# First full raw-Bass DLRM tower: indirect gathers, three CIN layers with hi/lo float32r splitting, a software pipeline over 16 batch blocks on five engines, and the top MLP

A Trainium2 kernel in raw Bass, reviewed for correctness before it was run.

## The reference

~~~python
import numpy as np
import jax
import jax.numpy as jnp
def _softmax(x, axis=-1):
    return jax.nn.softmax(x, axis=axis)
def _gelu(x):
    return jax.nn.gelu(x, approximate=True)
def _silu(x):
    return jax.nn.silu(x)
def _sigmoid(x):
    return jax.nn.sigmoid(x)
def _layernorm(x, axis=-1, eps=1e-05):
    m = jnp.mean(x, axis=axis, keepdims=True)
    v = jnp.var(x, axis=axis, keepdims=True)
    return (x - m) / jnp.sqrt(v + eps)
def _scatter_add(tgt, idx, src, axis=0):
    return tgt.at[idx].add(src)
def _segment_sum(src, seg, n):
    return jax.ops.segment_sum(src, seg, n)
kernel_name = 'mk_dlrm_tower_d1_rec_r8_5718ca'
def setup_inputs(seed: int=0):
    np.random.seed(seed)
    _w = jnp.asarray
    def _rec_inputs():
        import jax
        import jax.numpy as jnp
        _tk = jax.random.key(seed)
        dense_ctx = jax.random.normal(jax.random.fold_in(_tk, 190), (512, 16), jnp.float32)
        ids = jnp.stack([jax.random.randint(jax.random.fold_in(_tk, 200 + f), (512,), 0, v, jnp.int32) for f, v in enumerate([125000, 1000, 125000, 125000, 125000, 125000, 1250, 1250, 12500, 1250, 1000, 12500, 125000, 125000, 1000, 1250, 12500, 1000, 125000, 12500, 125000, 125000, 125000, 125000, 1000, 125000, 1000, 12500, 125000, 12500, 1250, 1250, 1000, 1250, 1250, 12500, 1250, 12500, 1250])], axis=1)
        tbl_0 = 0.05 * jax.random.normal(jax.random.fold_in(_tk, 500 + 0), (125000, 16), jnp.float32)
        tbl_1 = 0.05 * jax.random.normal(jax.random.fold_in(_tk, 500 + 1), (1000, 16), jnp.float32)
        tbl_2 = 0.05 * jax.random.normal(jax.random.fold_in(_tk, 500 + 2), (125000, 16), jnp.float32)
        tbl_3 = 0.05 * jax.random.normal(jax.random.fold_in(_tk, 500 + 3), (125000, 16), jnp.float32)
        tbl_4 = 0.05 * jax.random.normal(jax.random.fold_in(_tk, 500 + 4), (125000, 16), jnp.float32)
        tbl_5 = 0.05 * jax.random.normal(jax.random.fold_in(_tk, 500 + 5), (125000, 16), jnp.float32)
        tbl_6 = 0.05 * jax.random.normal(jax.random.fold_in(_tk, 500 + 6), (1250, 16), jnp.float32)
        tbl_7 = 0.05 * jax.random.normal(jax.random.fold_in(_tk, 500 + 7), (1250, 16), jnp.float32)
        tbl_8 = 0.05 * jax.random.normal(jax.random.fold_in(_tk, 500 + 8), (12500, 16), jnp.float32)
        tbl_9 = 0.05 * jax.random.normal(jax.random.fold_in(_tk, 500 + 9), (1250, 16), jnp.float32)
        tbl_10 = 0.05 * jax.random.normal(jax.random.fold_in(_tk, 500 + 10), (1000, 16), jnp.float32)
        tbl_11 = 0.05 * jax.random.normal(jax.random.fold_in(_tk, 500 + 11), (12500, 16), jnp.float32)
        tbl_12 = 0.05 * jax.random.normal(jax.random.fold_in(_tk, 500 + 12), (125000, 16), jnp.float32)
        tbl_13 = 0.05 * jax.random.normal(jax.random.fold_in(_tk, 500 + 13), (125000, 16), jnp.float32)
        tbl_14 = 0.05 * jax.random.normal(jax.random.fold_in(_tk, 500 + 14), (1000, 16), jnp.float32)
        tbl_15 = 0.05 * jax.random.normal(jax.random.fold_in(_tk, 500 + 15), (1250, 16), jnp.float32)
        tbl_16 = 0.05 * jax.random.normal(jax.random.fold_in(_tk, 500 + 16), (12500, 16), jnp.float32)
        tbl_17 = 0.05 * jax.random.normal(jax.random.fold_in(_tk, 500 + 17), (1000, 16), jnp.float32)
        tbl_18 = 0.05 * jax.random.normal(jax.random.fold_in(_tk, 500 + 18), (125000, 16), jnp.float32)
        tbl_19 = 0.05 * jax.random.normal(jax.random.fold_in(_tk, 500 + 19), (12500, 16), jnp.float32)
        tbl_20 = 0.05 * jax.random.normal(jax.random.fold_in(_tk, 500 + 20), (125000, 16), jnp.float32)
        tbl_21 = 0.05 * jax.random.normal(jax.random.fold_in(_tk, 500 + 21), (125000, 16), jnp.float32)
        tbl_22 = 0.05 * jax.random.normal(jax.random.fold_in(_tk, 500 + 22), (125000, 16), jnp.float32)
        tbl_23 = 0.05 * jax.random.normal(jax.random.fold_in(_tk, 500 + 23), (125000, 16), jnp.float32)
        tbl_24 = 0.05 * jax.random.normal(jax.random.fold_in(_tk, 500 + 24), (1000, 16), jnp.float32)
        tbl_25 = 0.05 * jax.random.normal(jax.random.fold_in(_tk, 500 + 25), (125000, 16), jnp.float32)
        tbl_26 = 0.05 * jax.random.normal(jax.random.fold_in(_tk, 500 + 26), (1000, 16), jnp.float32)
        tbl_27 = 0.05 * jax.random.normal(jax.random.fold_in(_tk, 500 + 27), (12500, 16), jnp.float32)
        tbl_28 = 0.05 * jax.random.normal(jax.random.fold_in(_tk, 500 + 28), (125000, 16), jnp.float32)
        tbl_29 = 0.05 * jax.random.normal(jax.random.fold_in(_tk, 500 + 29), (12500, 16), jnp.float32)
        tbl_30 = 0.05 * jax.random.normal(jax.random.fold_in(_tk, 500 + 30), (1250, 16), jnp.float32)
        tbl_31 = 0.05 * jax.random.normal(jax.random.fold_in(_tk, 500 + 31), (1250, 16), jnp.float32)
        tbl_32 = 0.05 * jax.random.normal(jax.random.fold_in(_tk, 500 + 32), (1000, 16), jnp.float32)
        tbl_33 = 0.05 * jax.random.normal(jax.random.fold_in(_tk, 500 + 33), (1250, 16), jnp.float32)
        tbl_34 = 0.05 * jax.random.normal(jax.random.fold_in(_tk, 500 + 34), (1250, 16), jnp.float32)
        tbl_35 = 0.05 * jax.random.normal(jax.random.fold_in(_tk, 500 + 35), (12500, 16), jnp.float32)
        tbl_36 = 0.05 * jax.random.normal(jax.random.fold_in(_tk, 500 + 36), (1250, 16), jnp.float32)
        tbl_37 = 0.05 * jax.random.normal(jax.random.fold_in(_tk, 500 + 37), (12500, 16), jnp.float32)
        tbl_38 = 0.05 * jax.random.normal(jax.random.fold_in(_tk, 500 + 38), (1250, 16), jnp.float32)
        _rk = jax.random.fold_in(_tk, 7)
        W_top1 = 0.05 * jax.random.normal(jax.random.fold_in(_tk, 801), (400, 512), jnp.float32)
        W_top2 = 0.0441942 * jax.random.normal(jax.random.fold_in(_tk, 802), (512, 256), jnp.float32)
        W_top3 = 0.0625 * jax.random.normal(jax.random.fold_in(_tk, 803), (256, 1), jnp.float32)
        b_top1 = jnp.zeros((512,), jnp.float32)
        b_top2 = jnp.zeros((256,), jnp.float32)
        return (dense_ctx, ids, tbl_0, tbl_1, tbl_2, tbl_3, tbl_4, tbl_5, tbl_6, tbl_7, tbl_8, tbl_9, tbl_10, tbl_11, tbl_12, tbl_13, tbl_14, tbl_15, tbl_16, tbl_17, tbl_18, tbl_19, tbl_20, tbl_21, tbl_22, tbl_23, tbl_24, tbl_25, tbl_26, tbl_27, tbl_28, tbl_29, tbl_30, tbl_31, tbl_32, tbl_33, tbl_34, tbl_35, tbl_36, tbl_37, tbl_38, W_top1, b_top1, W_top2, b_top2, W_top3)
    dense_ctx, ids, tbl_0, tbl_1, tbl_2, tbl_3, tbl_4, tbl_5, tbl_6, tbl_7, tbl_8, tbl_9, tbl_10, tbl_11, tbl_12, tbl_13, tbl_14, tbl_15, tbl_16, tbl_17, tbl_18, tbl_19, tbl_20, tbl_21, tbl_22, tbl_23, tbl_24, tbl_25, tbl_26, tbl_27, tbl_28, tbl_29, tbl_30, tbl_31, tbl_32, tbl_33, tbl_34, tbl_35, tbl_36, tbl_37, tbl_38, W_top1, b_top1, W_top2, b_top2, W_top3 = _rec_inputs()
    def _L0_rec_setup():
        import jax, jax.numpy as jnp
        import numpy as np
        B, F0, D = (512, 39, 16)
        CIN = [128, 128, 128]
        def _cin_layer(X0, Xi, W, b):
            H = W.shape[0]
            F0_, Fi = (X0.shape[1], Xi.shape[1])
            Wr = W.reshape(H, F0_, Fi)
            return jnp.einsum('hjk,bjd,bkd->bhd', Wr, X0, Xi) + b[None, :, None]
        key = jax.random.key(seed)
        ks = jax.random.split(key, 4)
        x = jax.random.normal(ks[0], (B, F0, D), dtype=jnp.float32)
        fields = [F0] + CIN
        inp = {'embedded_features': x}
        for i in range(len(CIN)):
            cin = F0 * fields[i]
            cout = fields[i + 1]
            kw = jax.random.fold_in(ks[1], i)
            inp[f'W{i}'] = jax.random.normal(kw, (cout, cin), dtype=jnp.float32) / np.sqrt(cin)
            inp[f'b{i}'] = jnp.zeros((cout,), dtype=jnp.float32)
        return inp
    _L0_rec_all = _L0_rec_setup()
    _L0_rec_in = {k: v for k, v in _L0_rec_all.items() if k in ('W0', 'b0', 'W1', 'b1', 'W2', 'b2')}
    del _L0_rec_all
    return {'dense_ctx': dense_ctx, 'ids': ids, 'tbl_0': tbl_0, 'tbl_1': tbl_1, 'tbl_2': tbl_2, 'tbl_3': tbl_3, 'tbl_4': tbl_4, 'tbl_5': tbl_5, 'tbl_6': tbl_6, 'tbl_7': tbl_7, 'tbl_8': tbl_8, 'tbl_9': tbl_9, 'tbl_10': tbl_10, 'tbl_11': tbl_11, 'tbl_12': tbl_12, 'tbl_13': tbl_13, 'tbl_14': tbl_14, 'tbl_15': tbl_15, 'tbl_16': tbl_16, 'tbl_17': tbl_17, 'tbl_18': tbl_18, 'tbl_19': tbl_19, 'tbl_20': tbl_20, 'tbl_21': tbl_21, 'tbl_22': tbl_22, 'tbl_23': tbl_23, 'tbl_24': tbl_24, 'tbl_25': tbl_25, 'tbl_26': tbl_26, 'tbl_27': tbl_27, 'tbl_28': tbl_28, 'tbl_29': tbl_29, 'tbl_30': tbl_30, 'tbl_31': tbl_31, 'tbl_32': tbl_32, 'tbl_33': tbl_33, 'tbl_34': tbl_34, 'tbl_35': tbl_35, 'tbl_36': tbl_36, 'tbl_37': tbl_37, 'tbl_38': tbl_38, 'W_top1': W_top1, 'b_top1': b_top1, 'W_top2': W_top2, 'b_top2': b_top2, 'W_top3': W_top3, 'L0_rec_W0': _L0_rec_in['W0'], 'L0_rec_b0': _L0_rec_in['b0'], 'L0_rec_W1': _L0_rec_in['W1'], 'L0_rec_b1': _L0_rec_in['b1'], 'L0_rec_W2': _L0_rec_in['W2'], 'L0_rec_b2': _L0_rec_in['b2']}
def reference(dense_ctx, ids, tbl_0, tbl_1, tbl_2, tbl_3, tbl_4, tbl_5, tbl_6, tbl_7, tbl_8, tbl_9, tbl_10, tbl_11, tbl_12, tbl_13, tbl_14, tbl_15, tbl_16, tbl_17, tbl_18, tbl_19, tbl_20, tbl_21, tbl_22, tbl_23, tbl_24, tbl_25, tbl_26, tbl_27, tbl_28, tbl_29, tbl_30, tbl_31, tbl_32, tbl_33, tbl_34, tbl_35, tbl_36, tbl_37, tbl_38, W_top1, b_top1, W_top2, b_top2, W_top3, L0_rec_W0, L0_rec_b0, L0_rec_W1, L0_rec_b1, L0_rec_W2, L0_rec_b2):
    import jax
    import jax.numpy as jnp
    def _L0_rec_ref(embedded_features, W0, b0, W1, b1, W2, b2):
        import jax, jax.numpy as jnp
        import numpy as np
        B, F0, D = (512, 39, 16)
        CIN = [128, 128, 128]
        def _cin_layer(X0, Xi, W, b):
            H = W.shape[0]
            F0_, Fi = (X0.shape[1], Xi.shape[1])
            Wr = W.reshape(H, F0_, Fi)
            return jnp.einsum('hjk,bjd,bkd->bhd', Wr, X0, Xi) + b[None, :, None]
        X0 = embedded_features
        Ws = [(W0, b0), (W1, b1), (W2, b2)]
        Xi = X0
        res = []
        for W, b in Ws:
            Xi = _cin_layer(X0, Xi, W, b)
            res.append(Xi.sum(axis=2))
        return jnp.concatenate(res, axis=1)
    e = jnp.stack([tbl_0[ids[:, 0]], tbl_1[ids[:, 1]], tbl_2[ids[:, 2]], tbl_3[ids[:, 3]], tbl_4[ids[:, 4]], tbl_5[ids[:, 5]], tbl_6[ids[:, 6]], tbl_7[ids[:, 7]], tbl_8[ids[:, 8]], tbl_9[ids[:, 9]], tbl_10[ids[:, 10]], tbl_11[ids[:, 11]], tbl_12[ids[:, 12]], tbl_13[ids[:, 13]], tbl_14[ids[:, 14]], tbl_15[ids[:, 15]], tbl_16[ids[:, 16]], tbl_17[ids[:, 17]], tbl_18[ids[:, 18]], tbl_19[ids[:, 19]], tbl_20[ids[:, 20]], tbl_21[ids[:, 21]], tbl_22[ids[:, 22]], tbl_23[ids[:, 23]], tbl_24[ids[:, 24]], tbl_25[ids[:, 25]], tbl_26[ids[:, 26]], tbl_27[ids[:, 27]], tbl_28[ids[:, 28]], tbl_29[ids[:, 29]], tbl_30[ids[:, 30]], tbl_31[ids[:, 31]], tbl_32[ids[:, 32]], tbl_33[ids[:, 33]], tbl_34[ids[:, 34]], tbl_35[ids[:, 35]], tbl_36[ids[:, 36]], tbl_37[ids[:, 37]], tbl_38[ids[:, 38]]], axis=1)
    z = _L0_rec_ref(e, L0_rec_W0, L0_rec_b0, L0_rec_W1, L0_rec_b1, L0_rec_W2, L0_rec_b2)
    z = z.reshape(z.shape[0], -1)
    h = jnp.concatenate([z, dense_ctx], axis=1)
    h = jnp.maximum(h @ W_top1 + b_top1, 0.0)
    h = jnp.maximum(h @ W_top2 + b_top2, 0.0)
    y = h @ W_top3
    return y
_drawn_inputs = setup_inputs
def setup_inputs(seed=0):
    import zlib
    import numpy as np
    out = dict(_drawn_inputs(seed))
    spreads = {'b_top1': (0.0, 0.1),
     'b_top2': (0.0, 0.1),
     'L0_rec_b0': (0.0, 0.1),
     'L0_rec_b1': (0.0, 0.1),
     'L0_rec_b2': (0.0, 0.1)}
    factors = {'tbl_0': 8.0,
     'tbl_1': 5.783,
     'tbl_2': 5.268,
     'tbl_3': 7.325,
     'tbl_4': 8.0,
     'tbl_5': 8.0,
     'tbl_6': 8.0,
     'tbl_7': 6.969,
     'tbl_8': 8.0,
     'tbl_9': 8.0,
     'tbl_10': 8.0,
     'tbl_11': 6.264,
     'tbl_12': 8.0,
     'tbl_13': 8.0,
     'tbl_14': 4.346,
     'tbl_15': 5.815,
     'tbl_16': 8.0,
     'tbl_17': 8.0,
     'tbl_18': 8.0,
     'tbl_19': 5.996,
     'tbl_20': 7.152,
     'tbl_21': 8.0,
     'tbl_22': 8.0,
     'tbl_23': 8.0,
     'tbl_24': 8.0,
     'tbl_25': 7.407,
     'tbl_26': 5.749,
     'tbl_27': 8.0,
     'tbl_28': 8.0,
     'tbl_29': 8.0,
     'tbl_30': 6.908,
     'tbl_31': 5.989,
     'tbl_32': 8.0,
     'tbl_33': 6.941,
     'tbl_34': 8.0,
     'tbl_35': 6.936,
     'tbl_36': 8.0,
     'tbl_37': 6.768,
     'tbl_38': 8.0,
     'L0_rec_W0': 3.231}
    for name, (base, spread) in spreads.items():
        noise = np.random.default_rng([zlib.crc32(name.encode()), seed]).standard_normal(out[name].shape)
        drawn = base * np.exp(spread * noise) if base else spread * noise
        out[name] = jnp.asarray(drawn.astype(out[name].dtype))
    for name, factor in factors.items():
        out[name] = (out[name] * factor).astype(out[name].dtype)
    return out
~~~

## The kernel

A first version; none has passed the check yet.

The kernel gathers 39 embeddings per sample and runs the batch in 16 blocks of 32 samples. Layer 0 folds W0 into 20 symmetric diagonals. Layer 1 uses three float32r matmuls on hi/lo parts, followed by a weighted field sum shared by VectorE, ScalarE and GpSimd. Layer 2 is reduced to one product with `g2`, whose extra ones column also yields the layer-1 pooled sum. Each step prepares the next block while it finishes the present one, ordered by hand-counted semaphores, and SBUF is reused in early, middle and late phases.

~~~python
from contextlib import ExitStack
import numpy as np
import concourse.bass as bass
from concourse import mybir
ALU = mybir.AluOpType
ACT = mybir.ActivationFunctionType
AX_X = mybir.AxisListType.X
F32 = mybir.dt.float32
F32R = mybir.dt.float32r
I32 = mybir.dt.int32
P = 128
B, F, D = 512, 39, 16
H = 128
NDELTA = (F + 1) // 2
PER_CHUNK = 3
PAIR_CHUNKS = -(-NDELTA // PER_CHUNK)
PAIRS = PER_CHUNK * F
LO = 64
XROWS = LO + F
BLOCK_B = 32
NBLOCKS = B // BLOCK_B
COLS = BLOCK_B * D
TILE_B = P // D
TILES = COLS // P
BTILES = B // P
FE = F + 1
JC = 4
CHUNKS = -(-F // JC)
SLOTS = TILES * CHUNKS
VBANKS = 4
FIELDS = [list(range(c * JC, min(c * JC + JC, F))) for c in range(CHUNKS)]
ACT_CHUNKS = [1, 4, 6, 9]
DVE_CHUNKS = [c for c in range(CHUNKS) if c not in ACT_CHUNKS]
STT_TILE = sum(len(FIELDS[c]) for c in DVE_CHUNKS) + 1
MUL_TILE = sum(len(FIELDS[c]) for c in ACT_CHUNKS)
NSUM = len(ACT_CHUNKS)
POOL_TILE = NSUM + 2
POOL_BLOCK = TILES * (1 + POOL_TILE)
SIDE = 3 + PAIR_CHUNKS
S_SPLIT, S_TURN, S_TURNED, S_REP, S_REPPED = 0, 4, 5, 7, 9
S_PAIR, S_QUAD, S_L0 = 10, 11, 13
S_X1 = 33
X1_PARTS = [(0, COLS - P), (COLS - P, COLS)]
LAG_G2, LAG_G2E = 5, 7
NBIAS = 11
GATHERED_FIRST = F + 15
def bass_dlrm(nc, ids, tables, dense, w_top1, b_top1, w_top2, b_top2, w_top3,
              w0, b0, w1, b1, w2, b2, ident_c, sel_c, mask_c, y):
    ctx = ExitStack()
    with ctx:
        def sb(name, shape, dt=F32, stack=ctx):
            return stack.enter_context(nc.sbuf_tensor(name, shape, dt))
        def sem(name):
            return ctx.enter_context(nc.semaphore(name))
        early = ExitStack()
        w0_raw = sb("w0_raw", [P, F * F], F32, early)
        w0_sym = sb("w0_sym", [P, NDELTA, F], F32, early)
        w1_raw = sb("w1_raw", [P, F * H], F32, early)
        w2_raw = sb("w2_raw", [P, F * H], F32, early)
        sel_raw = sb("sel_raw", [XROWS, (PAIR_CHUNKS + 1) * PAIRS + FE], F32, early)
        dense_raw = sb("dense_raw", [P, BTILES, D], F32, early)
        early.close()
        g2 = sb("g2", [P, FE, B])
        middle = ExitStack()
        w1_hi = sb("w1_hi", [P, F * H], F32R, middle)
        w1_lo = sb("w1_lo", [P, F * H], F32R, middle)
        middle.close()
        late = ExitStack()
        wt1 = sb("wt1", [P, 3, 512], F32, late)
        wt1_dense = sb("wt1_dense", [D, 512], F32, late)
        wt2 = sb("wt2", [P, 4, 256], F32, late)
        h1 = sb("h1", [P, 4, B], F32, late)
        h2 = sb("h2", [P, 2, B], F32, late)
        z3 = sb("z3", [P, B], F32, late)
        y_row = sb("y_row", [1, B], F32, late)
        late.close()
        middle_again = sb("w1_place", [P, 2 * F * H])
        del middle_again
        ids_sb = sb("ids_sb", [P, BTILES, F], I32)
        emb = sb("emb", [P, BTILES, F * D])
        emb_block = sb("emb_block", [BLOCK_B, F * D])
        emb_parts = sb("emb_parts", [BLOCK_B, D, XROWS], F32R)
        ident = sb("ident", [P, P])
        ident_r = sb("ident_r", [BLOCK_B, BLOCK_B], F32R)
        mask = sb("mask", [P, TILE_B])
        sel = sb("sel", [XROWS, (PAIR_CHUNKS + 1) * PAIRS + FE], F32R)
        w0_t = sb("w0_t", [PAIRS, PAIR_CHUNKS, H])
        w2_t = sb("w2_t", [P, F * H])
        x0 = sb("x0", [XROWS, COLS], F32R)
        x0_rep = sb("x0_rep", [PAIRS, COLS])
        quad = sb("quad", [PAIRS, 2, COLS])
        x0_t_next = sb("x0_t_next", [P, TILES, F])
        x0_t = sb("x0_t", [P, TILES, FE])
        x1 = sb("x1", [P, COLS])
        x1_hi = sb("x1_hi", [P, COLS], F32R)
        x1_lo = sb("x1_lo", [P, COLS], F32R)
        acc = sb("acc", [P, 2, 2, H])
        prod = sb("prod", [P, NSUM, JC * H])
        part = sb("part", [P, JC * H])
        x2_t = sb("x2_t", [P, 2, H])
        spread = sb("spread", [P, TILES, TILE_B * FE])
        b0_sb = sb("b0_sb", [P, 1])
        b1_row = sb("b1_row", [P, H])
        b2_sb = sb("b2_sb", [P, 1])
        b2_x16 = sb("b2_x16", [P, 1])
        bt1_sb = sb("bt1_sb", [P, 4])
        bt2_sb = sb("bt2_sb", [P, 2])
        wt3 = sb("wt3", [P, 2])
        dense_t = sb("dense_t", [D, B])
        z1 = sb("z1", [P, B])
        v = ctx.enter_context(nc.psum_tensor("v", [P, VBANKS, 512], F32))
        side = ctx.enter_context(nc.psum_tensor("side", [P, 2, 512], F32))
        x1_ps = ctx.enter_context(nc.psum_tensor("x1_ps", [P, COLS], F32))
        g2_ps = ctx.enter_context(nc.psum_tensor("g2_ps", [P, 512], F32))
        sel_rep = sel[:, 0:PAIRS]
        sel_fields = sel[:, (PAIR_CHUNKS + 1) * PAIRS:]
        def sel_pair(c):
            return sel[:, (1 + c) * PAIRS:(1 + c) * PAIRS + pairs(c)]
        def pairs(c):
            return min(PER_CHUNK, NDELTA - PER_CHUNK * c) * F
        s_ids, s_w0, s_w1, s_w2 = sem("s_ids"), sem("s_w0"), sem("s_w1"), sem("s_w2")
        s_const, s_bias, s_dense = sem("s_const"), sem("s_bias"), sem("s_dense")
        s_gathered = [sem(f"s_gathered{t}") for t in range(BTILES)]
        s_block = sem("s_block")
        s_top = sem("s_top")
        s_out = sem("s_out")
        s_zeroed = sem("s_zeroed")
        s_sym = sem("s_sym")
        s_sel = sem("s_sel")
        s_tr = sem("s_tr")
        s_tr_hi = sem("s_tr_hi")
        s_tr_lo = sem("s_tr_lo")
        s_scaled = sem("s_scaled")
        s_hi = sem("s_hi")
        s_lo = sem("s_lo")
        s_side = sem("s_side")
        s_x0 = sem("s_x0")
        s_rep = sem("s_rep")
        s_x0t = sem("s_x0t")
        s_quad = sem("s_quad")
        s_l0 = sem("s_l0")
        s_x1 = sem("s_x1")
        s_x1h = sem("s_x1h")
        s_x1l = sem("s_x1l")
        s_z1 = sem("s_z1")
        s_cur = sem("s_cur")
        s_v = sem("s_v")
        s_stt = sem("s_stt")
        s_mul = sem("s_mul")
        s_pool = sem("s_pool")
        s_g2 = sem("s_g2")
        s_g2e = sem("s_g2e")
        s_z3 = sem("s_z3")
        s_z3e = sem("s_z3e")
        s_m1, s_m1e = sem("s_m1"), sem("s_m1e")
        s_m2, s_m2e = sem("s_m2"), sem("s_m2e")
        s_y, s_ye = sem("s_y"), sem("s_ye")
        W1_GROUP0 = 4
        W2_GROUP0 = W1_GROUP0 + CHUNKS
        GROUPS = W2_GROUP0 + CHUNKS
        def stt_done(g):
            t, c = divmod(g, CHUNKS)
            return STT_TILE * t + sum(len(FIELDS[x]) for x in DVE_CHUNKS if x <= c)
        def mul_done(g):
            t, c = divmod(g, CHUNKS)
            return MUL_TILE * t + sum(len(FIELDS[x]) for x in ACT_CHUNKS if x <= c)
        def pool_done(t, step):
            return TILES + POOL_TILE * t + step
        block = ctx.enter_context(nc.Block())
        @block.sync
        def _(sp):
            sp.dma_start(ids_sb[:, :, :], ids.rearrange("(t p) f -> p t f", p=P)).then_inc(s_ids, 16)
            sp.dma_start(w0_raw[:, :], w0).then_inc(s_w0, 16)
            sp.dma_start(ident[:, :], ident_c).then_inc(s_const, 16)
            sp.dma_start(sel_raw[:, :], sel_c).then_inc(s_const, 16)
            sp.dma_start(mask[:, :], mask_c).then_inc(s_const, 16)
            sp.dma_start(w1_raw[:, :], w1).then_inc(s_w1, 16)
            sp.dma_start(dense_raw[:, :, :], dense.rearrange("(t p) f -> p t f", p=P)).then_inc(s_dense, 16)
            sp.dma_start(b0_sb[:, :], b0.rearrange("(h o) -> h o", o=1)).then_inc(s_bias, 16)
            sp.dma_start(b2_sb[:, :], b2.rearrange("(h o) -> h o", o=1)).then_inc(s_bias, 16)
            sp.dma_start(b1_row[:, :], b1.rearrange("(o h) -> o h", o=1).broadcast_to([P, H])).then_inc(s_bias, 16)
            for c in range(4):
                sp.dma_start(bt1_sb[:, c:c + 1], b_top1[c * P:(c + 1) * P].rearrange("(h o) -> h o", o=1)).then_inc(s_bias, 16)
            for c in range(2):
                sp.dma_start(bt2_sb[:, c:c + 1], b_top2[c * P:(c + 1) * P].rearrange("(h o) -> h o", o=1)).then_inc(s_bias, 16)
                sp.dma_start(wt3[:, c:c + 1], w_top3[c * P:(c + 1) * P, :]).then_inc(s_bias, 16)
            sp.dma_start(w2_raw[:, :], w2).then_inc(s_w2, 16)
            for m in range(NBLOCKS):
                t, q = divmod(m, P // BLOCK_B)
                if q == 0:
                    sp.wait_ge(s_gathered[t], 16 * F)
                if m >= 1:
                    sp.wait_ge(s_lo, m)
                sp.dma_start(emb_block[:, :], emb[q * BLOCK_B:(q + 1) * BLOCK_B, t, :]).then_inc(s_block, 16)
            sp.wait_ge(s_v, SLOTS * NBLOCKS)
            sp.dma_start(wt1[:, :, :], w_top1[0:3 * P, :].rearrange("(c p) m -> p c m", p=P)).then_inc(s_top, 16)
            sp.dma_start(wt1_dense[:, :], w_top1[3 * P:3 * P + D, :]).then_inc(s_top, 16)
            sp.dma_start(wt2[:, :, :], w_top2.rearrange("(c p) m -> p c m", p=P)).then_inc(s_top, 16)
            sp.wait_ge(s_ye, 1)
            sp.dma_start(y.rearrange("b o -> o b"), y_row[:, :]).then_inc(s_out, 16)
            sp.wait_ge(s_out, 16)
        @block.gpsimd
        def _(pool):
            order = [(t, j) for t in range(BTILES) for j in range(F)]
            def gather(n):
                for t, j in order[:n]:
                    nc.gpsimd.indirect_dma_start(
                        emb[:, t, j * D:(j + 1) * D], None, tables[j],
                        bass.IndirectOffsetOnAxis(ids_sb[:, t, j:j + 1], 0)).then_inc(s_gathered[t], 16)
                del order[:n]
            def spread_x0(n, t, first):
                if t == 0:
                    pool.wait_ge(s_cur, n + 1)
                if not first:
                    pool.wait_ge(s_g2, n * TILES + t + 1 - TILES)
                nc.gpsimd.tensor_tensor(
                    spread[:, t, :].rearrange("p (b j) -> p b j", b=TILE_B),
                    mask[:, :].unsqueeze(2).broadcast_to([P, TILE_B, FE]),
                    x0_t[:, t, :].unsqueeze(1).broadcast_to([P, TILE_B, FE]), ALU.mult).then_inc(s_pool, 1)
            def sum_tile(n, t, first):
                base, muls = n * POOL_BLOCK, n * (TILES * MUL_TILE)
                for k in range(1, NSUM):
                    w = len(FIELDS[ACT_CHUNKS[k]]) * H
                    pool.wait_ge(s_mul, muls + mul_done(t * CHUNKS + ACT_CHUNKS[k]))
                    pool.wait_ge(s_pool, base + pool_done(t, k - 1))
                    nc.gpsimd.tensor_tensor(part[:, 0:w], prod[:, 0, 0:w] if k == 1 else part[:, 0:w],
                                            prod[:, k, 0:w], ALU.add).then_inc(s_pool, 1)
                pool.wait_ge(s_pool, base + pool_done(t, NSUM - 1))
                nc.gpsimd.tensor_tensor(part[:, 0:2 * H], part[:, 0:2 * H], part[:, 2 * H:4 * H],
                                        ALU.add).then_inc(s_pool, 1)
                pool.wait_ge(s_pool, base + pool_done(t, NSUM))
                nc.gpsimd.tensor_tensor(part[:, 0:H], part[:, 0:H], part[:, H:2 * H], ALU.add).then_inc(s_pool, 1)
                pool.wait_ge(s_pool, base + pool_done(t, NSUM + 1))
                pool.wait_ge(s_stt, n * (TILES * STT_TILE) + STT_TILE * (t + 1))
                if not (first and t < 2):
                    pool.wait_ge(s_g2, n * TILES + t - 1)
                nc.gpsimd.tensor_tensor(x2_t[:, t % 2, :], part[:, 0:H], acc[:, t % 2, 0, :],
                                        ALU.add).then_inc(s_pool, 1)
            pool.wait_ge(s_ids, 16)
            gather(GATHERED_FIRST)
            pool.wait_ge(s_const, 48)
            n, turn = 0, 0
            while order:
                for t in range(TILES):
                    spread_x0(n, t, n == 0)
                for t in range(TILES):
                    sum_tile(n, t, n == 0)
                    gather(2 + turn % 2)
                    turn += 1
                n += 1
            with pool.Fori(n, NBLOCKS) as i:
                for t in range(TILES):
                    spread_x0(i, t, False)
                for t in range(TILES):
                    sum_tile(i, t, False)
        @block.scalar
        def _(act):
            def split_hi(m, first):
                act.wait_ge(s_block, 16 * (m + 1))
                if first:
                    act.wait_ge(s_zeroed, 2)
                else:
                    act.wait_ge(s_side, SIDE * m - SIDE + 1)
                nc.scalar.activation(emb_parts[:, :, 0:F], emb_block[:, :].rearrange("b (j d) -> b d j", d=D),
                                     ACT.Copy).then_inc(s_hi, 1)
            def copy_x0(m):
                act.wait_ge(s_side, SIDE * m + 1)
                nc.scalar.activation(x0[:, :].rearrange("p (b d) -> p d b", d=D),
                                     side[0:XROWS, 0, :].rearrange("p (d b) -> p d b", d=D),
                                     ACT.Copy).then_inc(s_x0, 1)
            def copy_rep(m, first):
                act.wait_ge(s_side, SIDE * m + 2)
                if not first:
                    act.wait_ge(s_quad, PAIR_CHUNKS * m)
                nc.scalar.activation(x0_rep[:, :], side[0:PAIRS, 1, :], ACT.Copy).then_inc(s_rep, 1)
            def copy_x1(m, first):
                act.wait_ge(s_l0, PAIR_CHUNKS * (m + 1))
                if not first:
                    act.wait_ge(s_x1l, 2 * m)
                    act.wait_ge(s_z1, m)
                nc.scalar.activation(x1[:, :], x1_ps[:, :], ACT.Identity, bias=b0_sb[:, 0:1]).then_inc(s_x1, 1)
            def x1_split_hi(m, part, first):
                a, b = X1_PARTS[part]
                act.wait_ge(s_x1, m + 1)
                if not first:
                    act.wait_ge(s_v, SLOTS * m - SLOTS + CHUNKS * (b // P))
                nc.scalar.activation(x1_hi[:, a:b], x1[:, a:b], ACT.Copy).then_inc(s_x1h, 1)
            def products(n, g, first):
                t, c = divmod(g, CHUNKS)
                k = ACT_CHUNKS.index(c)
                if g == ACT_CHUNKS[0]:
                    act.wait_ge(s_cur, n + 1)
                if not (first and t == 0):
                    before = max(k, 1)
                    act.wait_ge(s_pool, n * POOL_BLOCK + (pool_done(t - 1, before) if t else
                                                          pool_done(TILES - 1, before) - POOL_BLOCK))
                act.wait_ge(s_v, n * SLOTS + g + 1)
                for x, j in enumerate(FIELDS[c]):
                    nc.scalar.activation(prod[:, k, x * H:(x + 1) * H], v[:, g % VBANKS, x * H:(x + 1) * H],
                                         ACT.Copy, scale=x0_t[:, t, j:j + 1]).then_inc(s_mul, 1)
            def copy_g2(n, t):
                b_at = n * BLOCK_B + t * TILE_B
                act.wait_ge(s_g2, n * TILES + t + 1)
                act.wait_ge(s_tr_hi, GROUPS)
                nc.scalar.activation(g2[:, :, bass.ds(b_at, TILE_B)],
                                     g2_ps[:, 0:TILE_B * FE].rearrange("p (b j) -> p j b", b=TILE_B),
                                     ACT.Copy).then_inc(s_g2e, 1)
            def step(n, first=False, last=False):
                for g in range(SLOTS):
                    if g == 0 and not first:
                        x1_split_hi(n, 1, False)
                    if not last:
                        m = n + 1
                        if g == S_SPLIT:
                            split_hi(m, False)
                        if g == S_TURNED:
                            copy_x0(m)
                        if g == S_REPPED:
                            copy_rep(m, False)
                        if g == S_X1:
                            copy_x1(m, False)
                            x1_split_hi(m, 0, False)
                    t, lag = divmod(g - LAG_G2E, CHUNKS)
                    if lag == 0 and t >= 1:
                        copy_g2(n, t - 1)
                    if lag == 0 and t == 0 and not first:
                        copy_g2(n - 1, TILES - 1)
                    if g % CHUNKS in ACT_CHUNKS:
                        products(n, g, first)
            act.wait_ge(s_const, 48)
            nc.scalar.activation(sel[:, :], sel_raw[:, :], ACT.Copy).then_inc(s_sel, 1)
            nc.scalar.activation(ident_r[:, :], ident[0:BLOCK_B, 0:BLOCK_B], ACT.Copy).then_inc(s_sel, 1)
            for s in range(GROUPS):
                act.wait_ge(s_tr, s + 1)
                bank = v[:, s % VBANKS, :]
                if s < 3:
                    rows, c0, c1 = [(PAIRS, 0, 4), (PAIRS, 4, 6), (pairs(6), 6, 7)][s]
                    nc.scalar.activation(w0_t[0:rows, c0:c1, :].rearrange("p c h -> p (c h)"),
                                         bank[0:rows, 0:(c1 - c0) * H], ACT.Copy).then_inc(s_tr_hi, 1)
                elif s == 3:
                    nc.scalar.activation(dense_t[:, :], bank[0:D, :], ACT.Copy).then_inc(s_tr_hi, 1)
                else:
                    dst, c = (w1_hi, s - W1_GROUP0) if s < W2_GROUP0 else (w2_t, s - W2_GROUP0)
                    w = len(FIELDS[c]) * H
                    nc.scalar.activation(dst[:, c * JC * H:c * JC * H + w], bank[:, 0:w], ACT.Copy).then_inc(s_tr_hi, 1)
            act.wait_ge(s_bias, 16 * NBIAS)
            nc.scalar.mul(b2_x16[:, :], b2_sb[:, :], float(D)).then_inc(s_scaled, 1)
            split_hi(0, True)
            copy_x0(0)
            copy_rep(0, True)
            copy_x1(0, True)
            for part in range(2):
                x1_split_hi(0, part, True)
            step(0, first=True)
            with act.Fori(1, NBLOCKS - 1) as i:
                step(i)
            step(NBLOCKS - 1, last=True)
            copy_g2(NBLOCKS - 1, TILES - 1)
            act.wait_ge(s_scaled, 1)
            act.wait_ge(s_z3, 1)
            nc.scalar.activation(z3[:, :], v[:, 0, :], ACT.Identity, bias=b2_x16[:, 0:1]).then_inc(s_z3e, 1)
            for c in range(4):
                act.wait_ge(s_m1, c + 1)
                nc.scalar.activation(h1[:, c, :], side[:, c % 2, :], ACT.Relu, bias=bt1_sb[:, c:c + 1]).then_inc(s_m1e, 1)
            for c in range(2):
                act.wait_ge(s_m2, c + 1)
                nc.scalar.activation(h2[:, c, :], v[:, 1 + c, :], ACT.Relu, bias=bt2_sb[:, c:c + 1]).then_inc(s_m2e, 1)
            act.wait_ge(s_y, 1)
            nc.scalar.activation(y_row[:, :], x1_ps[0:1, :], ACT.Copy).then_inc(s_ye, 1)
        @block.vector
        def _(dve):
            def split_lo(m):
                dve.wait_ge(s_hi, m + 1)
                nc.vector.tensor_tensor(emb_parts[:, :, LO:LO + F], emb_block[:, :].rearrange("b (j d) -> b d j", d=D),
                                        emb_parts[:, :, 0:F].bitcast(F32), ALU.subtract).then_inc(s_lo, 1)
            def copy_x0_t(m, first):
                dve.wait_ge(s_side, SIDE * m + 3)
                if not first:
                    dve.wait_ge(s_cur, m)
                nc.vector.tensor_copy(x0_t_next[:, :, :],
                                      side[:, 0, 0:TILES * FE].rearrange("p (t j) -> p t j", j=FE)[:, :, 0:F]
                                      ).then_inc(s_x0t, 1)
            def pair_products(m, c, first):
                w = pairs(c)
                if c == 0:
                    dve.wait_ge(s_rep, m + 1)
                if not (first and c < 2):
                    dve.wait_ge(s_l0, PAIR_CHUNKS * m + c - 1)
                dve.wait_ge(s_side, SIDE * m + 4 + c)
                nc.vector.tensor_tensor(quad[0:w, c % 2, :], side[0:w, (3 + c) % 2, :], x0_rep[0:w, :],
                                        ALU.mult).then_inc(s_quad, 1)
            def x1_split_lo(m, part):
                a, b = X1_PARTS[part]
                dve.wait_ge(s_x1h, 2 * m + part + 1)
                nc.vector.tensor_tensor(x1_lo[:, a:b], x1[:, a:b], x1_hi[:, a:b].bitcast(F32),
                                        ALU.subtract).then_inc(s_x1l, 1)
            def sum_x1(m):
                nc.vector.tensor_reduce(z1[:, bass.ds(m * BLOCK_B, BLOCK_B)],
                                        x1[:, :].rearrange("p (b d) -> p b d", d=D), AX_X,
                                        ALU.add).then_inc(s_z1, 1)
            def move_x0_t(n, first):
                dve.wait_ge(s_x0t, n + 1)
                if not first:
                    dve.wait_ge(s_mul, n * (TILES * MUL_TILE))
                    dve.wait_ge(s_stt, n * (TILES * STT_TILE))
                    dve.wait_ge(s_pool, n * POOL_BLOCK - POOL_BLOCK + TILES)
                nc.vector.tensor_copy(x0_t[:, :, 0:F], x0_t_next[:, :, :]).then_inc(s_cur, 1)
            def sums(n, g, first):
                t, c = divmod(g, CHUNKS)
                base = n * (TILES * STT_TILE) + t * STT_TILE
                k = sum(len(FIELDS[x]) for x in DVE_CHUNKS if x < c)
                if g == 0:
                    dve.wait_ge(s_cur, n + 1)
                if k == 0 and not (first and t < 2):
                    dve.wait_ge(s_pool, n * POOL_BLOCK + (pool_done(t - 2, POOL_TILE) if t >= 2 else
                                                          pool_done(TILES + t - 2, POOL_TILE) - POOL_BLOCK))
                dve.wait_ge(s_v, n * SLOTS + g + 1)
                for x, j in enumerate(FIELDS[c]):
                    into, term, weight = acc[:, t % 2, k % 2, :], v[:, g % VBANKS, x * H:(x + 1) * H], x0_t[:, t, j:j + 1]
                    if k >= 2:
                        dve.wait_ge(s_stt, base + k - 1)
                    if k == 1:
                        nc.vector.tensor_scalar(into, term, weight, None, ALU.mult).then_inc(s_stt, 1)
                    else:
                        nc.vector.scalar_tensor_tensor(out=into, in0=term, scalar=weight,
                                                       in1=b1_row[:, :] if k == 0 else into,
                                                       op0=ALU.mult, op1=ALU.add).then_inc(s_stt, 1)
                    k += 1
                if c == DVE_CHUNKS[-1]:
                    dve.wait_ge(s_stt, base + k)
                    nc.vector.tensor_tensor(acc[:, t % 2, 0, :], acc[:, t % 2, 0, :], acc[:, t % 2, 1, :],
                                            ALU.add).then_inc(s_stt, 1)
            def step(n, first=False, last=False):
                for g in range(SLOTS):
                    if g == 0:
                        if not first:
                            x1_split_lo(n, 1)
                        move_x0_t(n, first)
                    if not last:
                        m = n + 1
                        if g == S_SPLIT + 1:
                            split_lo(m)
                        if g == S_REPPED:
                            copy_x0_t(m, False)
                        c, off = divmod(g - S_QUAD, 3)
                        if off == 0 and 0 <= c < PAIR_CHUNKS:
                            pair_products(m, c, False)
                        if g == S_X1 + 1:
                            x1_split_lo(m, 0)
                            sum_x1(m)
                    if g % CHUNKS in DVE_CHUNKS:
                        sums(n, g, first)
            nc.vector.memset(emb_parts[:, :, F:LO].bitcast(F32), 0.0).then_inc(s_zeroed, 1)
            nc.vector.memset(x0_t[:, :, F:FE], 1.0).then_inc(s_zeroed, 1)
            dve.wait_ge(s_w0, 16)
            nc.vector.tensor_copy(w0_sym[:, 0, :], w0_raw[:, 0:F * F:F + 1])
            for delta in range(1, NDELTA):
                for j0, j1, wrap in ((0, F - delta, 0), (F - delta, F, F)):
                    a = j0 * (F + 1) + delta - wrap
                    b = j0 * (F + 1) + F * delta - F * wrap
                    last_row = (j1 - j0 - 1) * (F + 1) + 1
                    ins = nc.vector.tensor_tensor(w0_sym[:, delta, j0:j1], w0_raw[:, a:a + last_row:F + 1],
                                                  w0_raw[:, b:b + last_row:F + 1], ALU.add)
            ins.then_inc(s_sym, 1)
            for c in range(CHUNKS):
                a, w = c * JC * H, len(FIELDS[c]) * H
                dve.wait_ge(s_tr_hi, W1_GROUP0 + c + 1)
                nc.vector.tensor_tensor(w1_lo[:, a:a + w], v[:, (W1_GROUP0 + c) % VBANKS, 0:w],
                                        w1_hi[:, a:a + w].bitcast(F32), ALU.subtract).then_inc(s_tr_lo, 1)
            dve.wait_ge(s_bias, 16 * NBIAS)
            split_lo(0)
            copy_x0_t(0, True)
            for c in range(PAIR_CHUNKS):
                pair_products(0, c, True)
            for part in range(2):
                x1_split_lo(0, part)
            sum_x1(0)
            step(0, first=True)
            with dve.Fori(1, NBLOCKS - 1) as i:
                step(i)
            step(NBLOCKS - 1, last=True)
        @block.tensor
        def _(pe):
            def turn(m, first):
                pe.wait_ge(s_lo, m + 1)
                if not first:
                    pe.wait_ge(s_quad, PAIR_CHUNKS * m - 1)
                else:
                    pe.wait_ge(s_sel, 2)
                for d in range(D):
                    ins = nc.tensor.matmul(side[0:XROWS, 0, d * BLOCK_B:(d + 1) * BLOCK_B], emb_parts[:, d, :],
                                           ident_r[:, :], start=True, stop=True)
                ins.then_inc(s_side, 1)
            def replicate(m, first):
                pe.wait_ge(s_x0, m + 1)
                if first:
                    pe.wait_ge(s_sel, 1)
                else:
                    pe.wait_ge(s_quad, PAIR_CHUNKS * m)
                nc.tensor.matmul(side[0:PAIRS, 1, :], sel_rep, x0[:, :], start=True, stop=True).then_inc(s_side, 1)
            def turn_back(m):
                for t in range(TILES):
                    ins = nc.tensor.matmul(side[:, 0, t * FE:(t + 1) * FE], x0[:, t * P:(t + 1) * P], sel_fields,
                                           start=True, stop=True)
                ins.then_inc(s_side, 1)
            def pair_rows(m, c):
                if c == 0:
                    pe.wait_ge(s_rep, m + 1)
                elif c == 1:
                    pe.wait_ge(s_x0t, m + 1)
                else:
                    pe.wait_ge(s_quad, PAIR_CHUNKS * m + c - 1)
                nc.tensor.matmul(side[0:pairs(c), (3 + c) % 2, :], sel_pair(c), x0[:, :], start=True,
                                 stop=True).then_inc(s_side, 1)
            def layer0(m, c, first):
                if c == 0 and not first:
                    pe.wait_ge(s_x1, m)
                pe.wait_ge(s_quad, PAIR_CHUNKS * m + c + 1)
                nc.tensor.matmul(x1_ps[:, :], w0_t[0:pairs(c), c, :], quad[0:pairs(c), c % 2, :], start=(c == 0),
                                 stop=(c == PAIR_CHUNKS - 1)).then_inc(s_l0, 1)
            def layer1(n, g, first):
                t, c = divmod(g, CHUNKS)
                if c == 0 and t in (0, TILES - 1):
                    pe.wait_ge(s_x1l, 2 * n + 1 + (t > 0))
                if not (first and g < VBANKS):
                    was = g - VBANKS
                    back = was < 0
                    was += SLOTS * back
                    if was % CHUNKS in DVE_CHUNKS:
                        pe.wait_ge(s_stt, n * (TILES * STT_TILE) + stt_done(was) - back * TILES * STT_TILE)
                    else:
                        pe.wait_ge(s_mul, n * (TILES * MUL_TILE) + mul_done(was) - back * TILES * MUL_TILE)
                w = len(FIELDS[c]) * H
                a = c * JC * H
                hi, lo, out = x1_hi[:, t * P:(t + 1) * P], x1_lo[:, t * P:(t + 1) * P], v[:, g % VBANKS, 0:w]
                nc.tensor.matmul(out, hi, w1_hi[:, a:a + w], start=True, stop=False)
                nc.tensor.matmul(out, hi, w1_lo[:, a:a + w], start=False, stop=False)
                nc.tensor.matmul(out, lo, w1_hi[:, a:a + w], start=False, stop=True).then_inc(s_v, 1)
            def form_g2(n, t, first):
                if not (first and t == 0):
                    pe.wait_ge(s_g2e, n * TILES + t)
                pe.wait_ge(s_pool, n * POOL_BLOCK + pool_done(t, POOL_TILE))
                nc.tensor.matmul(g2_ps[:, 0:TILE_B * FE], x2_t[:, t % 2, :], spread[:, t, :], start=True,
                                 stop=True).then_inc(s_g2, 1)
            def step(n, first=False, last=False):
                for g in range(SLOTS):
                    layer1(n, g, first)
                    if not last:
                        m = n + 1
                        if g == S_TURN:
                            turn(m, False)
                        if g == S_REP:
                            replicate(m, False)
                            turn_back(m)
                        c, off = divmod(g - S_PAIR, 3)
                        if off == 0 and 0 <= c < PAIR_CHUNKS:
                            pair_rows(m, c)
                        c, off = divmod(g - S_L0, 3)
                        if off == 0 and 0 <= c < PAIR_CHUNKS:
                            layer0(m, c, False)
                    t, lag = divmod(g - LAG_G2, CHUNKS)
                    if lag == 0 and t >= 1:
                        form_g2(n, t - 1, first)
                    if lag == 0 and t == 0 and not first:
                        form_g2(n - 1, TILES - 1, False)
            pe.wait_ge(s_const, 48)
            for s in range(GROUPS):
                if s >= VBANKS:
                    pe.wait_ge(s_tr_hi, s - VBANKS + 1)
                    if s - VBANKS >= W1_GROUP0:
                        pe.wait_ge(s_tr_lo, min(s - VBANKS - W1_GROUP0 + 1, CHUNKS))
                bank = v[:, s % VBANKS, :]
                if s < 3:
                    if s == 0:
                        pe.wait_ge(s_sym, 1)
                    c0, c1 = [(0, 4), (4, 6), (6, 7)][s]
                    for c in range(c0, c1):
                        d0, d1 = PER_CHUNK * c, min(PER_CHUNK * c + PER_CHUNK, NDELTA)
                        ins = nc.tensor.transpose(bank[0:pairs(c), (c - c0) * H:(c - c0 + 1) * H],
                                                  w0_sym[:, d0:d1, :].rearrange("h e j -> h (e j)"), ident[:, :])
                elif s == 3:
                    pe.wait_ge(s_dense, 16)
                    for t in range(BTILES):
                        ins = nc.tensor.transpose(bank[0:D, t * P:(t + 1) * P], dense_raw[:, t, :], ident[:, :])
                else:
                    raw, c, loaded = (w1_raw, s - W1_GROUP0, s_w1) if s < W2_GROUP0 else (w2_raw, s - W2_GROUP0, s_w2)
                    pe.wait_ge(loaded, 16)
                    for x, j in enumerate(FIELDS[c]):
                        ins = nc.tensor.transpose(bank[:, x * H:(x + 1) * H], raw[:, j * H:(j + 1) * H], ident[:, :])
                ins.then_inc(s_tr, 1)
            turn(0, True)
            replicate(0, True)
            turn_back(0)
            for c in range(PAIR_CHUNKS):
                pair_rows(0, c)
                if c >= 1:
                    layer0(0, c - 1, True)
            layer0(0, PAIR_CHUNKS - 1, True)
            pe.wait_ge(s_tr_hi, GROUPS)
            pe.wait_ge(s_tr_lo, CHUNKS)
            step(0, first=True)
            with pe.Fori(1, NBLOCKS - 1) as i:
                step(i)
            step(NBLOCKS - 1, last=True)
            form_g2(NBLOCKS - 1, TILES - 1, False)
            pe.wait_ge(s_g2e, NBLOCKS * TILES)
            pe.wait_ge(s_mul, NBLOCKS * TILES * MUL_TILE)
            pe.wait_ge(s_stt, NBLOCKS * TILES * STT_TILE)
            for j in range(F):
                ins = nc.tensor.matmul(v[:, 0, :], w2_t[:, j * H:(j + 1) * H], g2[:, j, :], start=(j == 0),
                                       stop=(j == F - 1))
            ins.then_inc(s_z3, 1)
            pe.wait_ge(s_top, 48)
            pe.wait_ge(s_z1, NBLOCKS)
            for c in range(4):
                cols = slice(c * P, (c + 1) * P)
                if c >= 2:
                    pe.wait_ge(s_m1e, c - 1)
                out = side[:, c % 2, :]
                nc.tensor.matmul(out, wt1_dense[:, cols], dense_t[:, :], start=True, stop=False)
                nc.tensor.matmul(out, wt1[:, 0, cols], z1[:, :], start=False, stop=False)
                nc.tensor.matmul(out, wt1[:, 1, cols], g2[:, F, :], start=False, stop=False)
                if c == 0:
                    pe.wait_ge(s_z3e, 1)
                nc.tensor.matmul(out, wt1[:, 2, cols], z3[:, :], start=False, stop=True).then_inc(s_m1, 1)
            for c in range(2):
                for k in range(4):
                    if c == 0:
                        pe.wait_ge(s_m1e, k + 1)
                    ins = nc.tensor.matmul(v[:, 1 + c, :], wt2[:, k, c * P:(c + 1) * P], h1[:, k, :], start=(k == 0),
                                           stop=(k == 3))
                ins.then_inc(s_m2, 1)
            for k in range(2):
                pe.wait_ge(s_m2e, k + 1)
                ins = nc.tensor.matmul(x1_ps[0:1, :], wt3[:, k:k + 1], h2[:, k, :], start=(k == 0), stop=(k == 1))
            ins.then_inc(s_y, 1)
def constants():
    ident = np.eye(P, dtype=np.float32)
    sel = np.zeros((XROWS, (PAIR_CHUNKS + 1) * PAIRS + FE), np.float32)
    for part in (0, LO):
        for r in range(PER_CHUNK):
            for j in range(F):
                sel[part + j, r * F + j] = 1.0
                for c in range(PAIR_CHUNKS):
                    if PER_CHUNK * c + r < NDELTA:
                        sel[part + (j + PER_CHUNK * c + r) % F, (1 + c) * PAIRS + r * F + j] = 1.0
        for j in range(F):
            sel[part + j, (PAIR_CHUNKS + 1) * PAIRS + j] = 1.0
    mask = np.zeros((P, TILE_B), np.float32)
    for p in range(P):
        mask[p, p // D] = 1.0
    return ident, sel, mask
def kernel(**inputs):
    import concourse.bacc as bacc
    from concourse.bass_utils import run_bass_kernel_spmd as run
    nc = bacc.Bacc("TRN2", target_bir_lowering=False, num_devices=1)
    arrays = {}
    def given(name, a):
        a = np.ascontiguousarray(a)
        arrays[f"in_{name}_dram"] = a
        return nc.dram_tensor(f"in_{name}_dram", a.shape, mybir.dt.from_np(a.dtype), kind="ExternalInput").ap()
    ids = given("ids", inputs["ids"])
    tables = [given(f"tbl_{j}", inputs[f"tbl_{j}"]) for j in range(F)]
    rest = [given(k, inputs[k]) for k in ("dense_ctx", "W_top1", "b_top1", "W_top2", "b_top2", "W_top3",
                                          "L0_rec_W0", "L0_rec_b0", "L0_rec_W1", "L0_rec_b1",
                                          "L0_rec_W2", "L0_rec_b2")]
    fixed = [given(k, a) for k, a in zip(("ident", "sel", "mask"), constants())]
    y = nc.dram_tensor("out_y_dram", (B, 1), F32, kind="ExternalOutput").ap()
    bass_dlrm(nc, ids, tables, *rest, *fixed, y)
    r = run(nc, [arrays], core_ids=[0])
    return r.results[0]["out_y_dram"]
~~~

## The check

The check is the build for the chip, then a run in the instruction-level simulator with its race detector on. The run must end, and the outputs must be finite and agree with the reference within bounds. The ways it can end:

A. it passes
B. a data race: two accesses to the same memory (SBUF, PSUM or DRAM) that nothing orders, a PSUM bank conflict among them
C. a semaphore race: a wait that different increments can meet, or an increment or clear that is not ordered with a wait and can change what the wait sees
D. deadlock or hang: instructions wait on each other for ever, whether the build finds the cycle, the simulator stops, or the run times out
E. NaN or inf turns up in an output or on the way
F. wrong values: finite, but they differ from the reference by more than the check allows
G. a read of memory that was never written or still holds another tile's data, or an access out of bounds
H. the build refuses the kernel: no space, an operand or instruction that the hardware rules do not allow, or a check of the builder such as low-precision accumulation
I. the chip stops the program with an error

## The review, before the run

**Space.** `g2` (81920 B) covers the closed `early` group (about 53.3 KB). `w1_place` (39936 B) keeps the place of `w1_hi`/`w1_lo` and covers `late` (28672 B). With the rest the total is about 208.5 KB, against about 212,800 B usable. PSUM takes 4+2+1+1 = 8 banks.

**Overlaid memory.** `copy_g2` waits `s_tr_hi >= GROUPS` (24), which follows every transpose out of `early`. The `wt1` loads wait `s_v >= 640`, the last read of W1. Both are safe.

**side banks.** SIDE = 10 increments per block, all from PE.
- `turn(m)` reuses bank 0 after `s_quad >= 7m-1`, which is pair chunk 5, the last user of bank 0.
- `replicate(m)` reuses bank 1 after 7m, which is chunk 6.
- Chunk 0 waits `s_rep`, chunk 1 waits `s_x0t`, and later chunks wait for the product two back.

**quad.** Seven chunks is odd, so chunk 0 of block m reuses the buffer of chunk 6 of block m-1. Its wait, `s_l0 >= 7m-1`, covers only chunk 5. The gap is closed elsewhere: `s_rep >= m+1` and `s_side >= 10m+4` follow PE instructions issued after `layer0(m-1, 6)`, and PE completes in order.

**v banks.** Slot g waits for slot g-4. STT_TILE = 25 and MUL_TILE = 15, so the per-block counts are 100 and 60. The `back` branch subtracts one whole block. Each slot has one reader engine, and the tail waits 1600 and 960 before reusing bank 0.

**acc, prod, part, x2_t.** GpSimd makes 4 + 4·6 = 28 increments per block.
- `acc` waits for GpSimd's final add two tiles back.
- `prod[k]` waits for step max(k,1) of the previous tile.
- `x2_t` waits `s_g2 >= 4n+t-1`.
- Same-engine read-after-write has its own waits (`base + k - 1`, `pool_done(t, k - 1)`).

**x0_t, x1.** `move_x0_t` waits for all multiplies, sums and spreads of the previous block. The x1 hi/lo parts meet at column 384; part 0 waits for 30 slots, part 1 for all 40. `copy_x1` waits for both low splits and `sum_x1`.

**Deadlock.** Spread t=3 of block n needs `form_g2(n-1, 3)` at PE slot 5. That needs chunks 0 and 1 of block n and GpSimd's finished block n-1. The chain turn 4, copy 5, replicate 7, copy 9, pair 10, product 11, layer0 13 always runs forward. The gathers number 54 plus 10 per block: 78 are issued in block 2 (needed in step 3), 117 in block 6 (step 7), and 156 in block 10 (step 11).

**DMA semaphores.** Shared ones are waited at full totals: 48, 176, 624, 48. `s_block` has one transfer in flight, because `s_lo >= m` gates the next.

**Indices and values.** The diagonal strides (40 steps, wrap at 39) stay within 1521 columns, and the row order (delta, j) matches `sel`. Columns 39:64 of `emb_parts` are zeroed before PE reads them. Only three fields of chunk 9 are read. `b2` is scaled by 16, and the top-layer row order is z1, z2, z3, dense. The dropped lo·lo term is negligible.

**PSUM flags.** In `turn` and `turn_back` several `start=True` matmuls share a side bank, but none accumulates there. The Trainium skill's "PSUM — Partial Sum Buffer" says the flag clears bits and keeps data. `x1_ps` has its own bank.

**Least trusted.** The float32r operands are carefully produced by rounding writes, except for `nc.vector.memset(emb_parts[:, :, F:LO].bitcast(F32), 0.0)`, a plain fp32 write into a float32r matmul operand. A strict producer check in the build could refuse it, although zero needs no rounding. The odd stationary widths (103, 117) and the many register-valued waits are further build risks. Moving widths are all even (32, 40, 384, 512). No line shown proves a refusal.

Chances: A 62%, B 7%, C 2%, D 5%, E 1%, F 4%, G 2%, H 16%, I 1%.

Forecast: A.

## The result

The version passed the check.

## Why

The pass shows that the build accepted the kernel, that the simulator ran to its end, that the race detector found nothing, and that the output was finite and within bounds. The ordering below is read from the code. No earlier try and no run with a part left out is shown, so every slip named here was not run.

**quad.** Seven chunks share two buffers, so chunk 0 of block m overwrites what chunk 6 of block m-1 left. The direct wait, `dve.wait_ge(s_l0, PAIR_CHUNKS * m + c - 1)`, gives 7m-1 and covers only chunk 5. `dve.wait_ge(s_side, SIDE * m + 4 + c)` closes the gap. That count needs `pair_rows(m, 0)`, which TensorE issues at slot 10 of the next step, while `layer0(m-1, 6)` was issued at slot 13 + 18 = 31 of the step before (or in the prologue), and matmuls complete in order. `dve.wait_ge(s_rep, m + 1)` closes it as well, since that count needs `replicate(m)`, also issued after that layer0.

**Side banks.** Chunk c of the pair products uses bank (3+c)%2, so chunk 5 is the last user of bank 0. `turn` waits for 7m-1, which is that product. That wait does not stand alone: `layer0(m-1, 6)` comes earlier in TensorE's order and already waits for `s_quad` to reach 7m, so a slip to 7m-2 in `turn` alone would not open the bank.

**Gathers.** This is the tightest progress argument. In step 3, `turn(4)` sits at slot 4 and needs all 78 gathers of the first two batch tiles. GpSimd cannot pass `spread_x0` for t = 3 of its block 3 until `form_g2(2, 3)`, which TensorE issues at slot 5, after that turn. The 78 gathers must therefore be issued by the end of GpSimd's block 2. The code issues 54 + 3·10 = 84. The later limits are 124 against 117 after block 6, and all 156 in block 10. With `GATHERED_FIRST` at 47 the count would be 77, and the two engines would wait on each other for ever.

**v banks.** `layer1` waits for the reader of slot g-4. The `back` branch takes off one block, 100 sums or 60 products, so the first four slots wait on the previous block's last four. Without the subtraction TensorE would wait for work of its own block that it has not yet fed.

**x1 parts.** Part 0 (columns 0 to 383) is rewritten at slot 33, after `s_v` has counted 30 slots, so tiles 0 to 2 are read. Part 1 waits for all 40. A part 0 that reached column 512 with the same wait value would overwrite the operand of tile 3 while it is in use.

**Overlaid memory.** `act.wait_ge(s_tr_hi, GROUPS)` comes before each write of `g2`, so all 24 transpose groups have finished with the early buffers. The loads of `wt1` and its neighbours wait for `s_v` to reach 640, after the last read of the W1 parts.

**Padding and ones.** Rows 39 to 63 of `x0` come from the memset columns of `emb_parts`. Left unwritten, those columns would be a read of memory that was never written, and the zero rows of `sel` would not remove that. GpSimd reads the ones column of `x0_t` without waiting on `s_zeroed` itself. The order comes through `s_zeroed`, `s_hi`, `s_lo`, `s_side`, `s_x0t` and `s_cur`.

**Values.** The hi and lo parts keep most of what a single float32r operand would drop. The error margin is not shown, nor how much of it the missing lo·lo product uses. The pass also does not show how close any wait came to binding.

## On a chip

No chip run is shown, so the silicon rounding of the float32r products, the true relative timing of the five engines and the speed stay open. The Trainium skill's "PSUM — Partial Sum Buffer" makes overlapping accesses to one bank and quadrant a hardware error. In the code every bank change of hands is guarded by a semaphore, but only a chip run would confirm it there.

## The review in hindsight

The forecast was right. The deciding step was on `quad`: the review saw that seven chunks over two buffers leave `s_l0 >= 7m-1` one short, and did not stop at the weak wait. It found `s_rep >= m+1` and `s_side >= 10m+4`, with TensorE's program order behind both. Its counts per block (10, 100, 60, 28) and its gather totals agree with the code.

The deadlock paragraph is thinner than the rest. It says the gathers are issued one step before they are needed, but not what would make lateness fatal, namely `turn` at slot 4 standing before `form_g2` at slot 5. It gives no slack either; that is six gathers at the tightest point. "always runs forward" is stated rather than shown for the stalls over the `v` banks.

The ones column of `x0_t`, read by an engine that never waits on `s_zeroed`, was not examined.

The largest doubt, 16% on the build, rested mostly on the fp32 memset into a float32r operand through `bitcast`. The build accepted that line here.

## What to carry to other kernels

When a direct wait looks one count short, look for a second wait on the same instruction whose increment comes from an engine that must already have finished the missing work, and check that engine's program order. For work fed in slices by one engine, such as gathers between sums, find the instruction at which that engine itself will block on the consumer, and count what has been issued by then. For buffers in overlaid memory, check that the first write of the new tenant by each engine or queue is ordered after every read and every write of each old one.
